# A change to a kernel

A Trainium2 kernel in raw Bass. Each change is traced through the code before it is run; then its result is given, and at the end why.

## The inputs

From the reference program:

~~~python
kernel_name = 'mk_xattn_seq_d1_seqx_r8_e6c2ed'
_drawn_inputs = setup_inputs
def setup_inputs(seed: int=0):
    np.random.seed(seed)
    _w = jnp.asarray
    def _rec_inputs():
        import jax
        import jax.numpy as jnp
        _rk = jax.random.key(seed)
        x = -0.0002928 + 1 * jax.random.normal(jax.random.fold_in(_rk, 1), (16, 100, 128), jnp.float32)
        _lenS = 100 - jax.random.randint(jax.random.fold_in(_rk, 7), (16,), 0, max(1, 100 // 4) + 1, jnp.int32)
        _lenS2 = 1444 - jax.random.randint(jax.random.fold_in(_rk, 8), (16,), 0, max(1, 1444 // 4) + 1, jnp.int32)
        _ctx_1024P = jax.random.normal(jax.random.fold_in(_rk, 11), (16, 16, 128), jnp.float32)
        _ctx_1024c = jax.random.dirichlet(jax.random.fold_in(_rk, 511), 0.3 * jnp.ones((16,), jnp.float32), (16, 1444))
        _ctx_1024t = jnp.einsum('bsk,bkd->bsd', _ctx_1024c, _ctx_1024P)
        _ctx_1024t = _ctx_1024t * jax.lax.rsqrt(jnp.mean(jnp.square(_ctx_1024t)) + 1e-12) * 0.953939
        ctx_1024 = -1.39393e-06 + 0.999914 * (_ctx_1024t + 0.3 * jax.random.normal(jax.random.fold_in(_rk, 611), (16, 1444, 128), jnp.float32))
        return (x, ctx_1024)
    x, ctx_1024 = _rec_inputs()
    def _L0_xattn_setup():
        import jax, jax.numpy as jnp
        import numpy as np
        B, L, D_E = (2, 256, 128)
        H, D_Q = (16, 64)
        EPS = 1e-05
        key = jax.random.key(seed)
        ks = jax.random.split(key, 12)
        s_in = 1.0 / np.sqrt(D_E)
        s_mid = 1.0 / np.sqrt(H * D_Q)
        return {'pre_q': jax.random.normal(ks[0], (B, L, D_E), jnp.float32), 'pre_k': jax.random.normal(ks[1], (B, L, D_E), jnp.float32), 'Wq': jax.random.normal(ks[2], (D_E, H * D_Q), jnp.float32) * s_in, 'bq': jnp.zeros((H * D_Q,), jnp.float32), 'Wk': jax.random.normal(ks[3], (D_E, H * D_Q), jnp.float32) * s_in, 'bk': jnp.zeros((H * D_Q,), jnp.float32), 'Wv': jax.random.normal(ks[4], (D_E, H * D_Q), jnp.float32) * s_in, 'bv': jnp.zeros((H * D_Q,), jnp.float32), 'Wo': jax.random.normal(ks[5], (H * D_Q, D_E), jnp.float32) * s_mid, 'bo': jnp.zeros((D_E,), jnp.float32), 'gamma': jnp.ones((D_E,), jnp.float32), 'beta': jnp.zeros((D_E,), jnp.float32)}
    _L0_xattn_all = _L0_xattn_setup()
    _L0_xattn_in = {k: v for k, v in _L0_xattn_all.items() if k in ('Wq', 'bq', 'Wk', 'bk', 'Wv', 'bv', 'Wo', 'bo', 'gamma', 'beta')}
    del _L0_xattn_all
    return {'x': x, 'ctx_1024': ctx_1024, 'L0_xattn_Wq': _L0_xattn_in['Wq'], 'L0_xattn_bq': _L0_xattn_in['bq'], 'L0_xattn_Wk': _L0_xattn_in['Wk'], 'L0_xattn_bk': _L0_xattn_in['bk'], 'L0_xattn_Wv': _L0_xattn_in['Wv'], 'L0_xattn_bv': _L0_xattn_in['bv'], 'L0_xattn_Wo': _L0_xattn_in['Wo'], 'L0_xattn_bo': _L0_xattn_in['bo'], 'L0_xattn_gamma': _L0_xattn_in['gamma'], 'L0_xattn_beta': _L0_xattn_in['beta']}
def setup_inputs(seed=0):
    import zlib
    import numpy as np
    out = dict(_drawn_inputs(seed))
    spreads = {'L0_xattn_bq': (0.0, 0.417),
     'L0_xattn_bk': (0.0, 0.8),
     'L0_xattn_bv': (0.0, 0.1),
     'L0_xattn_bo': (0.0, 0.1),
     'L0_xattn_gamma': (1.0, 0.2),
     'L0_xattn_beta': (0.0, 0.1)}
    factors = {}
    for name, (base, spread) in spreads.items():
        noise = np.random.default_rng([zlib.crc32(name.encode()), seed]).standard_normal(out[name].shape)
        drawn = base * np.exp(spread * noise) if base else spread * noise
        out[name] = jnp.asarray(drawn.astype(out[name].dtype))
    for name, factor in factors.items():
        out[name] = (out[name] * factor).astype(out[name].dtype)
    return out
~~~

## The kernel

This version passes the check below. Parts that the changes do not touch are left out, as marked.

~~~python
from contextlib import ExitStack
import concourse.bass as bass
from concourse import mybir
ALU = mybir.AluOpType
ACT = mybir.ActivationFunctionType
AX = mybir.AxisListType
F32 = mybir.dt.float32
F16 = mybir.dt.float16
# ... lines 9 to 15 stand in the diff
C_LEAST = 1e-30
NEVER = -1e30
def cross_attention_kernel(nc, x, ctx_in, Wq, bq, Wk, bk, Wv, bv, Wo, bo, gamma, beta, out):
    B, QL, D = x.shape
    KL = ctx_in.shape[1]
    H = Wq.shape[1] // HEAD_DIM
    D_H = H * HEAD_DIM
    PAIRS = H // 2
    ROWS = H * QL
    KT = -(-KL // P)
    KTAIL = KL - (KT - 1) * P
    assert 3 * KTAIL <= P and B % 2 == 0
# ... lines 28 to 38 left out
    TG = 4
    NT = KT // TG
    HG = 4
    NG = H // HG
    XG = 4
    NX = B // XG
    RING = 8
    P32S = 3
    UNSCALES = 4
    SCALE = float(HEAD_DIM) ** -0.5
    G_AT = 1
    G_AT_FIRST = 4
    LOAD_AT = 1
    STORE_AT = 2
# ... lines 53 to 62 stand in the diff
        return first_tile(b) + WHOLE
    def segments(n):
        pair, i = divmod(n, IN_PAIR)
# ... lines 66 to 78 left out
    with ExitStack() as es:
        def sb(name, shape, dt=F32):
            return es.enter_context(nc.sbuf_tensor(name, shape, dt))
        def sem(name):
            return es.enter_context(nc.semaphore(name))
# ... lines 84 to 93 left out
        ident = sb("ident", [P, P])
        early_sb = sb("early_sb", [P, 4, PAIRS, P])
        w_t = [early_sb[:, i] for i in range(3)]
        bv_wide = early_sb[:, 3]
        a16 = early_sb[:, 0:2].rearrange("p i c e -> p (i c e)").bitcast(F16).rearrange(
            "p (h i d) -> p h i d", i=2, d=P)
        x16 = early_sb[:, 2:4].rearrange("p i c e -> p (i c e)").bitcast(F16)[:, 0:2 * B * QL].rearrange(
            "p (b i q) -> p b i q", i=2, q=QL)
        wo_sb = sb("wo_sb", [P, PAIRS, P])
        bv_sb = sb("bv_sb", [P, PAIRS])
        ax_parts = sb("ax_parts", [P, 2, NG])
        ax_max = sb("ax_max", [P, 2])
        ax_top = sb("ax_top", [P, 2])
        ax_un = sb("ax_un", [P, 2])
        ax_scale = sb("ax_scale", [P, 2])
        g_un = sb("g_un", [P, 1])
        rows_sb = sb("rows_sb", [1, 3, P])
# ... lines 111 to 113 left out
        xT = sb("xT", [P, B, QL])
        a_sb = sb("a_sb", [P, H, P])
        m_sb = sb("m_sb", [P, H, P])
        gb_sb = sb("gb_sb", [P, H])
# ... lines 118 to 121 left out
        c_max = sb("c_max", [P, NT + 1])
        c_scaled = sb("c_scaled", [P, KT * D])
        c_top = sb("c_top", [P, 1])
# ... lines 125 to 138 left out
        z = sb("z", [QL, 2, D])
        stats = sb("stats", [QL, 2, 6])
        mv = sb("mv", [QL, 2, 2])
        vpe = sb("vpe", [QL, 2])
        rstd = sb("rstd", [QL, 2])
        mhalf = sb("mhalf", [QL, 1])
        zn = sb("zn", [QL, 2, D])
        zg = sb("zg", [QL, 2, D])
        y = sb("y", [QL, 2, D])
        ps = es.enter_context(nc.psum_tensor("ps", [P, 8, 512], F32))
# ... lines 149 to 158 stand in the diff
        s_zero = sem("key_padding_zeroed")
        s_never = sem("score_padding_set")
        s_bvw = sem("bv_spread")
        s_bqz = sem("bq_pairs_zeroed")
        s_clf = sem("first_context_lo_ready")
        s_gf = sem("first_queries_split")
        s_gb = sem("gb_ready")
        s_fill = sem("prologue_bank_filled")
        s_evd = sem("prologue_bank_emptied_by_vector")
# ... lines 168 to 170 left out
        s_ax = sem("ax_group_max")
        s_axc = sem("ax_partition_max")
        s_axa = sem("ax_max")
        s_axu = sem("ax_unscale_ready")
        s_axs = sem("ax_scale_ready")
        s_16h = sem("ax_hi_ready")
        s_16s = sem("ax_scaled")
# ... lines 178 to 184 stand in the diff
        s_chi = sem("context_hi_ready")
        s_cs = sem("context_scaled")
# ... lines 187 to 192 left out
        s_gv = sem("queries_copied")
        s_part = sem("queries_hi_ready")
        s_gs = sem("queries_split")
# ... lines 196 to 208 left out
        s_z = sem("residual_added")
# ... lines 210 to 212 left out
        s_rd = sem("rstd_ready")
        s_zn = sem("normed_ready")
# ... lines 215 to 236 stand in the diff
        def context_landed(b):
            return 16 * LOADS * (b // 2 + 1)
        def emptied(eng, k):
            if k in BY_VECTOR:
                eng.wait_ge(s_evd, BY_VECTOR.index(k) + 1)
            else:
                eng.wait_ge(s_eva, BY_SCALAR.index(k) + 1)
        def split(bank, n, w):
            return bank[:, 0:n * w].rearrange("p (n w) -> p n w", w=w)
        block = es.enter_context(nc.Block())
        @block.sync
        def _(sp):
            def load_context(b, g):
# ... lines 250 to 252 left out
                sp.dma_start(c_raw[:, par, a:e, :], whole).then_inc(s_c[par], 16)
                if g == NT - 1:
                    tail = ctx_in[b:b + 1, (KT - 1) * P:KL, :].rearrange("o p d -> p o d")
                    for i in range(3):
                        sp.dma_start(c_raw[i * KTAIL:(i + 1) * KTAIL, par, KT - 1:KT, :], tail).then_inc(s_c[par], 16)
            for half in range(2):
                cols = slice(half * D_H // 2, (half + 1) * D_H // 2)
                sp.dma_start(w_raw[0][:, cols], Wq[:, cols]).then_inc(s_w[0][half], 16)
            sp.wait_ge(s_zero, 1)
            for g in range(NT):
                load_context(0, g)
            sp.dma_start(x_sb[:, 0:XG, :], x[0:XG, :, :].rearrange("b q d -> q b d")).then_inc(s_x[0], 16)
            for half in range(2):
                cols = slice(half * D_H // 2, (half + 1) * D_H // 2)
                sp.dma_start(w_raw[2][:, cols], Wv[:, cols]).then_inc(s_w[2][half], 16)
# ... lines 268 to 277 stand in the diff
                if b > 1:
                    sp.wait_ge(s_sc, last_tile(b - 2) + 1)
                sp.dma_start_transpose(ct_hi[:, par, :].rearrange("p (t k) -> p t k", k=P),
                                       c_hi[:, par, :, :].rearrange("p t d -> p (t d)")).then_inc(s_cth[par], 16)
            def transpose_context_lo(b):
                par = b % 2
                if b == 0:
                    sp.wait_ge(s_clf, NT)
                else:
                    sp.wait_ge(s_cl, NT * b)
                if b > 1:
                    sp.wait_ge(s_sc, last_tile(b - 2) + 1)
                sp.dma_start_transpose(ct_lo[:, par, :].rearrange("p (t k) -> p t k", k=P),
                                       c_lo[:, par, :, :].rearrange("p t d -> p (t d)")).then_inc(s_ctl[par], 16)
            def transpose_hi(n):
                par = n % 2
                sp.wait_ge(s_hi, n + 1)
                if n > 1:
                    sp.wait_ge(s_pv, segments_before(n - 1))
                sp.dma_start_transpose(pt_hi[:, par, :, :], p_hi[:, par, 0:(KT - 1) * P]).then_inc(s_th[par], 16)
            def transpose_lo(n):
                par = n % 2
                sp.wait_ge(s_lo, n + 1)
# ... lines 301 to 309 left out
            for n in range(N + 2):
# ... lines 311 to 317 left out
                if LOAD_AT <= r < LOAD_AT + NT and w + 2 < B:
                    if r == LOAD_AT:
                        sp.wait_ge(s_chl, w + 1)
                    load_context(w + 2, r - LOAD_AT)
                if r == CT_HI_AT and w + 1 < B:
                    transpose_context_hi(w + 1)
                if r == CT_LO_AT and w + 1 < B:
# ... lines 325 to 327 left out
            store(B - 2)
            store(B - 1)
            for par in range(2):
                sp.wait_ge(s_out[par], 16 * (B // 2))
# ... lines 332 to 348 stand in the diff
            def project_queries(bank, b, g):
                for c in range(HG):
                    mm = pe.matmul(bank[:, c * QL:(c + 1) * QL], a_sb[:, HG * g + c, :], xT[:, b, :],
                                   start=True, stop=True)
                return mm
            def project_queries_16(bank, b, g):
                for c in range(HG):
                    for a_part, x_part in ((0, 0), (1, 0), (0, 1)):
                        mm = pe.matmul(bank[:, c * QL:(c + 1) * QL], a16[:, HG * g + c, a_part, :], x16[:, b, x_part, :],
                                       start=(a_part + x_part == 0), stop=(x_part == 1))
                return mm
            def project_out(bank, par, heads):
                for h in heads:
                    mm = pe.matmul(bank[0:QL, 0:P], o_t[:, par, h * QL:(h + 1) * QL], m_sb[:, h, :],
                                   start=(h == 0), stop=(h == H - 1), skip_group_check=True)
                return mm
            def transpose_weights(i, half, k):
                bank = take(k)
                pe.wait_ge(s_w[i][half], 16)
                for c in range(4):
                    col = (4 * half + c) * P
                    mm = pe.transpose(bank[:, c * P:(c + 1) * P], w_raw[i][:, col:col + P], ident[:, :])
                mm.then_inc(s_fill, 1)
            def transpose_x(g, k):
                bank = take(k)
                pe.wait_ge(s_x[0 if g == 0 else 1], 16)
                for c in range(XG):
                    mm = pe.transpose(bank[:, c * QL:(c + 1) * QL], x_sb[:, XG * g + c, :], ident[0:QL, 0:QL])
                return mm
            def head_products_by_two(lhs, rhs, g, k):
                even, odd = take(k), take(k + 1)
                for c in range(HG):
                    h = 2 * HG * (g // 2) + 2 * c
                    first = pe.matmul(even[:, c * P:(c + 1) * P], lhs[half_rows(h), h // 2, :],
                                      rhs[half_rows(h), h // 2, :], start=True, stop=True)
                    second = pe.matmul(odd[:, c * P:(c + 1) * P], lhs[half_rows(h + 1), h // 2, :],
                                       rhs[half_rows(h + 1), h // 2, :], start=True, stop=True)
                first.then_inc(s_fill, 1)
                second.then_inc(s_fill, 1)
            def head_products(lhs, rhs, g, k):
                bank = take(k)
                for c, h in enumerate(range(H)[every_other(g)]):
                    mm = pe.matmul(bank[:, c * P:(c + 1) * P], lhs[half_rows(h), h // 2, :],
                                   rhs[half_rows(h), h // 2, :], start=True, stop=True)
                mm.then_inc(s_fill, 1)
            def query_bias(bank):
                pe.wait_ge(s_bq, 32)
                for c in range(PAIRS):
# ... lines 397 to 402 stand in the diff
            for half in range(2):
                for i in range(2):
# ... lines 405 to 424 stand in the diff
                    pe.matmul(bank[:, 0:P], bv_wide[:, c, :], wo_sb[:, c, :], start=(c == 0), stop=False)
                pe.matmul(bank[:, 0:P], ones_row[:, :], rows_sb[:, 0, :], start=False, stop=True)
                pe.matmul(bank[:, P:2 * P], ones_row[:, :], rows_sb[:, 1, :], start=True, stop=True)
# ... lines 428 to 444 stand in the diff
                    if n == first_tile(b):
                        pe.wait_ge(s_cth[b % 2], 16 * (b // 2 + 1))
                    g = (row + rows - 1) // (HG * QL)
                    if b == 0 and g == 0:
                        pe.wait_ge(s_gf, 1)
                    elif row == 0 or g > (row - 1) // (HG * QL):
                        pe.wait_ge(s_gs, NG * b + g)
# ... lines 452 to 455 left out
                for part in range(3):
                    for k in range(3):
                        a, e = KEYW * k, min(KEYW * k + KEYW, KL)
                        for b, row, rows, at in segments(n):
# ... lines 460 to 463 left out
                            mm = pe.matmul(ps[at:at + rows, bank + k, 0:e - a], g, ct, start=(part == 0), stop=(part == 2))
                mm.then_inc(s_sc, 1)
            def weigh(n):
                par = n % 2
                for i, (b, row, rows, at) in enumerate(segments(n)):
# ... lines 469 to 479 left out
                    for t in range(KT):
                        c = c_hi[:, b % 2, t, :] if t < KT - 1 else c_tail[:, b % 2, :]
                        mm = pe.matmul(out_t, c, pt_lo[:, par, t, at:at + rows], start=False, stop=(t == KT - 1))
                    mm.then_inc(s_pv, 1)
# ... lines 484 to 504 stand in the diff
                            pe.wait_ge(s_16, 4)
                        project_queries_16(bank, b, g).then_inc(s_gj, 1)
                g = r - FIN_AT
# ... lines 508 to 514 stand in the diff
                        else:
                            pe.wait_ge(s_z, B - 2)
                        pe.wait_ge(s_ot, SEGS * w)
# ... lines 518 to 536 stand in the diff
                    job(n)
                else:
                    if n == N:
                        pe.wait_ge(s_z, B - 1)
                    pe.wait_ge(s_ot, segments_before(n - LAG))
                    project_out(ps[:, JOB_BANK, :], (B - 1) % 2, range(heads_in(n - LAG - 1) if n > N else 0, heads_in(n - LAG)))
            pe.wait_ge(s_ot, SEGS * B)
            project_out(ps[:, JOB_BANK, :], (B - 1) % 2, range(heads_in(N - 1), H)).then_inc(s_fin, 1)
# ... lines 545 to 564 stand in the diff
            return slice(HG * QL * g, HG * QL * (g + 1))
        def query_group(g):
            return g_raw[:, HG * g:HG * g + HG, :].rearrange("p h q -> p (h q)")
        @block.vector
        def _(dve):
            scaled = lambda o, i, by: dve.tensor_scalar(o, i, by, None, ALU.mult)
            def empty(k):
                empty_prologue(dve, k, s_evd, dve.tensor_copy, scaled)
# ... lines 573 to 575 left out
            dve.memset(ax_parts[:, :, :], 0.0).then_inc(s_axz, 1)
            dve.memset(ones_row[:, :], 1.0).then_inc(s_const, 1)
# ... lines 578 to 590 stand in the diff
                    dve.wait_ge(s_ot, SEGS * (b - UNSCALES + 1))
                un = unscale[:, b % UNSCALES:b % UNSCALES + 1]
                dve.tensor_scalar(un, c_top[:, :], C_LEAST, 1.0 / C_RANGE, ALU.max, ALU.mult).then_inc(s_us, 1)
                dve.wait_ge(s_us, b + 1)
                dve.reciprocal(alpha[:, b % 2:b % 2 + 1], un).then_inc(s_al, 1)
            def copy_queries(b, g, bank):
                heads = slice(HG * g, HG * g + HG)
                by = unscale[:, b % UNSCALES:b % UNSCALES + 1] if b < 3 else g_un_b[:, b % 2:b % 2 + 1]
                return dve.scalar_tensor_tensor(
                    out=g_raw[:, heads, :], in0=split(bank, HG, QL), scalar=by,
# ... lines 601 to 612 stand in the diff
                dve.scalar_tensor_tensor(out=c_lo[:, 0, tiles, :].rearrange("p t d -> p (t d)"),
# ... lines 614 to 621 stand in the diff
                copy_queries(0, g, job_bank(J_G + g)).then_inc(s_evd, 1)
                if g == 1:
                    dve.memset(ps[:, 2, LASTW:KEYW], NEVER).then_inc(s_never, 1)
# ... lines 625 to 637 stand in the diff
                dve.wait_ge(s_axz, 1)
                dve.tensor_reduce(result, data.rearrange("p i d -> p (i d)"), AX.X, ALU.max,
                                  apply_absolute_value=True).then_inc(s_ax, 1)
                if g == 2 * NG - 1:
# ... lines 642 to 654 stand in the diff
                dve.tensor_reduce(nmax[:, n % RING:n % RING + 1], ps[:, bank:bank + 3, 0:KEYW], AX.XY, ALU.max,
                                  negate=True).then_inc(s_nm, 1)
            def row_inverse(n):
                i = n % RING
                dve.wait_ge(s_exp, n + 1)
                dve.tensor_scalar(rsum[:, i:i + 1], psums[:, i:i + 1], 1.0 / P_RANGE, None, ALU.mult).then_inc(s_rs, 1)
                dve.wait_ge(s_rs, n + 1)
                dve.reciprocal(rinv[:, i:i + 1], rsum[:, i:i + 1]).then_inc(s_ri, 1)
            def lo_part(n):
# ... lines 664 to 667 left out
                dve.scalar_tensor_tensor(out=p_lo[:, par, 0:KL], in0=p32[:, n % P32S, 0:KL], scalar=rinv[:, i:i + 1],
                                         in1=p_hi[:, par, 0:KL], op0=ALU.mult, op1=ALU.subtract).then_inc(s_lo, 1)
            def take_queries(b, g):
                dve.wait_ge(s_gj, NG * (b - 1) + g + 1)
                dve.wait_ge(s_gsc, b + 1)
                dve.wait_ge(s_gs, NG * (b - 1) + g)
                copy_queries(b, g, ps[:, JOB_BANK, :]).then_inc(s_gv, 1)
            def take_rows(b):
# ... lines 676 to 680 left out
                dve.tensor_tensor(z[:, par, :], ps[0:QL, JOB_BANK, 0:D], x_sb[:, b, :], ALU.add).then_inc(s_z, 1)
                dve.wait_ge(s_z, b + 1)
# ... lines 683 to 685 left out
            def norm_rows(b):
                par = b % 2
                dve.wait_ge(s_rd, b + 1)
                dve.tensor_scalar(zn[:, par, :], z[:, par, :], mv[:, par, 0:1], rstd[:, par:par + 1], ALU.subtract,
                                  ALU.mult).then_inc(s_zn, 1)
            for n in range(N + 2):
# ... lines 692 to 697 left out
                    row_inverse(n - 1)
                if n >= 2:
# ... lines 700 to 724 stand in the diff
        def _(act):
            for half in range(2):
                cols = slice(half * D_H // 2, (half + 1) * D_H // 2)
                act.dma_start(w_raw[1][:, cols], Wk[:, cols]).then_inc(s_w[1][half], 16)
            act.wait_ge(s_bqz, 1)
            for i in range(2):
                rows = slice(HEAD_DIM * i, HEAD_DIM * i + HEAD_DIM)
                act.dma_start(bq_pairs[rows, :, i:i + 1], bq.rearrange("(c i p o) -> i p c o", i=2, p=HEAD_DIM, o=1)[i],
                              allow_slow_non_contiguous=True).then_inc(s_bq, 16)
            act.wait_ge(s_ident, 1)
            act.activation(table[:, :], ident[:, 0:1], ACT.Exp)
            scaled = lambda o, i, by: act.mul(o, i, by)
            def empty(k):
                empty_prologue(act, k, s_eva, act.copy, scaled)
            def context_hi(b, g):
                if g == 0:
                    act.wait_ge(s_al, b + 1)
                    if b > 1:
                        act.wait_ge(s_pv, SEGS * (b - 1))
# ... lines 744 to 754 stand in the diff
            def exponentials(n):
                i, bank = n % RING, 3 * (n % 2)
# ... lines 757 to 759 left out
                act.activation(p32[:, n % P32S, :].rearrange("p (k w) -> p k w", w=KEYW), ps[:, bank:bank + 3, 0:KEYW],
                               ACT.Exp, bias=nmax[:, i:i + 1], accum_out=psums[:, i:i + 1]).then_inc(s_exp, 1)
            def hi_part(n):
# ... lines 763 to 766 left out
                act.activation(p_hi[:, par, 0:KL], p32[:, n % P32S, 0:KL], ACT.Copy, scale=rinv[:, i:i + 1]).then_inc(s_hi, 1)
# ... lines 768 to 770 left out
                act.activation(p_lo[:, par, KL:KL + 2 * KTAIL].rearrange("p (i k) -> p i k", i=2), tail, ACT.Copy,
                               scale=rinv[:, i:i + 1]).then_inc(s_pt, 1)
            def take_result(n):
                for i, (b, row, rows, at) in enumerate(segments(n)):
# ... lines 775 to 777 left out
                    act.activation(o_t[:, b % 2, row:row + rows], ps[:, O_BANK, at:at + rows], ACT.Copy,
                                   scale=unscale[:, b % UNSCALES:b % UNSCALES + 1]).then_inc(s_ot, 1)
            for n in range(N + LAG):
# ... lines 781 to 786 left out
                if n >= N:
                    continue
# ... lines 789 to 805 stand in the diff
        def _(pool):
            pool.memset(ident[:, :], 0.0).then_inc(s_id0, 1)
            pool.wait_ge(s_id0, 1)
# ... lines 809 to 817 stand in the diff
                if b > 1:
                    pool.wait_ge(s_gv, NG * (b - 2))
                if b > 2:
                    pool.wait_ge(s_axs, 2)
                    pool.tensor_scalar(g_un_b[:, b % 2:b % 2 + 1], g_un[:, :], un, 1.0, ALU.mult, ALU.mult)
                pool.tensor_scalar(gb_b[:, b % 2, :], gb_sb[:, :], un, 1.0, ALU.mult, ALU.mult).then_inc(s_gsc, 1)
            def split_queries(b, g):
                par, cols = b % 2, query_columns(g)
                pool.wait_ge(s_gv, NG * (b - 1) + g + 1)
# ... lines 827 to 829 left out
                pool.wait_ge(s_part, NG * b + g + 1)
                pool.tensor_tensor(g_lo[:, par, cols], query_group(g), g_hi[:, par, cols], ALU.subtract).then_inc(s_gs, 1)
            def context_tail(b):
                par = b % 2
                if b > 1:
                    pool.wait_ge(s_pv, SEGS * (b - 1))
                pool.tensor_copy(c_tail[:, par, :], c_lo[:, par, KT - 1, :]).then_inc(s_tail, 1)
                pool.wait_ge(s_tail, b + 1)
                pool.tensor_copy(c_tail[0:2 * KTAIL, par, :], c_hi[0:2 * KTAIL, par, KT - 1, :]).then_inc(s_chl, 1)
            def context_lo(b):
# ... lines 840 to 850 left out
                pool.wait_ge(s_cl, NT * b)
# ... lines 852 to 858 left out
            def scale_rows(b):
                par = b % 2
                pool.wait_ge(s_zn, b + 1)
                pool.tensor_tensor(zg[:, par, :], zn[:, par, :], rows_b[0:QL, 1, :], ALU.mult).then_inc(s_zg, 1)
# ... lines 863 to 865 left out
                pool.tensor_tensor(y[:, par, :], zg[:, par, :], rows_b[0:QL, 2, :], ALU.add).then_inc(s_y, 1)
            def leave_lo(i, raw, parts, scale):
                n, w = raw.shape[1], raw.shape[2]
                at = c_scaled[:, 0:n * w].rearrange("p (n w) -> p n w", w=w)
                if i:
                    pool.wait_ge(s_16, i)
# ... lines 872 to 890 stand in the diff
                    query_scales(b)
# ... lines 892 to 918 stand in the diff
        'L0_xattn_Wo', 'L0_xattn_bo', 'L0_xattn_gamma', 'L0_xattn_beta']
_OUTS = [((16, 100, 128), 'float32')]
def kernel(**inputs):
# ... lines 922 to 931 left out
    for i, (shape, dtype) in enumerate(_OUTS):
# ... lines 933 to 938 left out
~~~

## The check

Each version is built for the chip and then run in the instruction-level simulator with its race detector on. The run must end, and the outputs must be finite and agree with the reference within bounds. A version can fail by a data race, a semaphore race, a deadlock, NaN or inf, wrong values, a read of memory that it has not written, or a refusal by the build. The simulator fills memory that was never written with NaN and refuses most reads of bytes that still belong to an earlier tile. The race detector takes semaphore waits and drains, with what follows from them, as order. Queue order serves between TensorE's matmuls and transposes, except in the row-tile case below; on another engine it does not order a compute instruction's write after an earlier compute instruction's read, whatever the distance. It also counts as data races, when nothing orders them, two engines on one PSUM bank and 32-partition quadrant, reads included; two matmuls from different row tiles of one tiling mode into one bank and quadrant; and two Pool instructions in which different Q7 cores both read or both write the same 16 partitions, the cores being counted from each operand's start partition. A wait on an engine's compute instruction covers its earlier compute instructions. Most reads of SBUF or PSUM bytes last written under another tensor's name are refused, padding included.

## Change 1, to the kernel above

~~~diff
--- before.py
+++ after.py
@@ -9,7 +9,6 @@
 P = 128
 HEAD_DIM = 64
 EPS = 1e-5
-RMAX = bass.bass_isa.ReduceOp.max
 C_RANGE = 2.0 ** 5
 AX_RANGE = 2.0 ** 14
 P_RANGE = 2.0 ** 14
@@ -53,10 +52,10 @@
     CHI_AT = 5
     FIN_AT = 6
     CMAX_AT = 8
-    CT_HI_AT = 9
-    CT_LO_AT = 10
+    CT_HI_AT = 6
+    CT_LO_AT = 7
     ROWS_AT = 10
-    NORM_AT = 11
+    TOP_AT = 11
     def first_tile(b):
         return IN_PAIR * (b // 2) + MIXED * (b % 2)
     def last_tile(b):
@@ -149,10 +148,14 @@
         O_BANK, JOB_BANK = 6, 7
         s_w = [[sem(f"w_loaded{i}_{half}") for half in range(2)] for i in range(3)]
         s_small = sem("small_loaded")
+        s_wo = sem("wo_loaded")
         s_x = [sem(f"x_loaded{i}") for i in range(2)]
         s_c = [sem(f"context_loaded{i}") for i in range(2)]
         s_bq = sem("bq_loaded")
         s_bvl = sem("bv_loaded")
+        s_top = sem("context_max_spread")
+        s_axt = sem("ax_max_spread")
+        s_ctop = sem("context_max_on_every_partition")
         s_const = sem("constants_set")
         s_id0 = sem("identity_zeroed")
         s_ident = sem("identity_ready")
@@ -178,7 +181,6 @@
         s_16 = sem("ax_split")
         s_am = sem("context_group_max")
         s_cm = sem("context_partition_max")
-        s_ca = sem("context_max")
         s_us = sem("unscale_ready")
         s_al = sem("alpha_ready")
         s_gsc = sem("query_scales_ready")
@@ -215,22 +217,23 @@
         s_zg = sem("gamma_applied")
         s_y = sem("y_ready")
         s_out = [sem(f"stored{i}") for i in range(2)]
-        J_A0, J_X, J_A1 = 4, 6, 7
+        J_A, J_X = 4, 8
         J_G = 9
-        J_V = J_G + NG
-        J_X1 = J_V + 2
-        J_X3 = J_X1 + 2
-        J_R = J_X3 + 1
-        J_M = J_R + 1
-        N_PRO = J_M + NG
-        BY_SCALAR = [1, 3, J_A0 + 1, J_A1 + 1, J_V, J_V + 1, J_X1 + 1, J_M + 1, J_M + 3]
+        J_V0, J_X1, J_V1, J_X2, J_M0, J_X3 = range(J_G + NG, J_G + NG + 6)
+        J_M1, J_M2, J_M3, J_R = range(J_X3 + 1, J_X3 + 5)
+        N_PRO = J_R + 1
+        J_M = (J_M0, J_M1, J_M2, J_M3)
+        BY_SCALAR = [1, 3, J_A + 1, J_A + 2, J_A + 3, J_X, J_V0, J_X1, J_V1, J_M0, J_M1, J_M3]
         BY_VECTOR = [k for k in range(N_PRO) if k not in BY_SCALAR]
-        ONCE = {0: J_V, 1: J_V + 1, 2: J_X1, 3: J_X1 + 1, 8: J_X3, 9: J_R, 10: J_M, 11: J_M + 1, 12: J_M + 2, 17: J_M + 3}
+        ONCE = {0: (J_V0, J_X1), 1: (J_V1, J_X2), 2: (J_M0, J_X3), 8: (J_M1,), 9: (J_M2,), 10: (J_M3,), 17: (J_R,)}
+        FIRST_TOP = 3
+        PARTS_AT = 3
+        AX_AT = 12
+        A16_AT = 13
+        X16_AT = 18
         WARM_UP = 12
         def job_bank(k):
-            return ps[:, k % 8 if k < J_V else O_BANK if k < J_X3 else JOB_BANK, :]
-        def a_group(k):
-            return k - J_A0 if k < J_X else 2 + k - J_A1
+            return ps[:, k % 8 if k < J_V0 else O_BANK if k in (J_V0, J_V1, J_M0) else JOB_BANK, :]
         def every_other(g):
             first = g // 2 * 2 * HG + g % 2
             return slice(first, first + 2 * HG - 1, 2)
@@ -268,10 +271,6 @@
             for g in range(NT):
                 load_context(1, g)
             sp.dma_start(x_sb[:, XG:B, :], x[XG:B, :, :].rearrange("b q d -> q b d")).then_inc(s_x[1], 16)
-            sp.dma_start(wo_sb[:, :, :], Wo.rearrange("(c p) o -> p c o", p=P)).then_inc(s_small, 16)
-            sp.dma_start(bv_sb[:, :], bv.rearrange("(c p) -> p c", p=P), allow_slow_non_contiguous=True).then_inc(s_bvl, 16)
-            for i, r in enumerate((bo, gamma, beta)):
-                sp.dma_start(rows_sb[:, i, :], r.rearrange("(o d) -> o d", o=1)).then_inc(s_small, 16)
             def transpose_context_hi(b):
                 par = b % 2
                 sp.wait_ge(s_chi, NT * (b + 1))
@@ -332,17 +331,11 @@
         @block.tensor
         def _(pe):
             def take(k):
-                if k >= J_X3:
-                    if k == J_X3:
-                        pe.wait_ge(s_gv, NG)
-                    elif k == J_M + 3:
-                        pe.wait_ge(s_gv, 2 * NG)
-                    else:
-                        emptied(pe, k - 1)
-                elif k > J_V:
-                    emptied(pe, k - 1)
-                elif 8 <= k < J_V:
-                    emptied(pe, k - 8)
+                if k == J_M1:
+                    pe.wait_ge(s_gv, NG)
+                elif k >= 8:
+                    emptied(pe, {J_V0: J_A + 2, J_X1: J_A + 3, J_V1: J_V0, J_X2: J_X1, J_M0: J_V1, J_X3: J_X2,
+                                 J_M2: J_M1, J_M3: J_M2, J_R: J_M3}.get(k, k - 8))
                 return job_bank(k)
             def half_rows(h):
                 return slice(HEAD_DIM * (h % 2), HEAD_DIM * (h % 2) + HEAD_DIM)
@@ -397,6 +390,16 @@
                     mm = pe.matmul(bank[:, XG * QL + 2 * c:XG * QL + 2 * c + 2], w_t[1][:, c, :], bq_pairs[:, c, :],
                                    start=True, stop=True)
                 return mm
+            def spread(column):
+                return column.to_broadcast([P, P])
+            def spread_context_max(bank, b):
+                pe.wait_ge(s_cm, b + 1)
+                pe.matmul(bank[:, 0:P], spread(c_max[:, NT:NT + 1]), ident[:, :], start=True, stop=True).then_inc(s_top, 1)
+            def spread_ax_max(bank):
+                pe.wait_ge(s_axc, 1)
+                for i in range(2):
+                    mm = pe.matmul(bank[:, i * P:(i + 1) * P], spread(ax_max[:, i:i + 1]), ident[:, :], start=True, stop=True)
+                mm.then_inc(s_axt, 1)
             pe.wait_ge(s_ident, 1)
             for _ in range(WARM_UP):
                 pe.transpose(ps[:, JOB_BANK, 0:P], ident[:, :], ident[:, :])
@@ -405,20 +408,22 @@
                     transpose_weights(i, half, 2 * half + i)
             for k in range(4):
                 emptied(pe, k)
-            head_products_by_two(w_t[0], w_t[1], 0, J_A0)
-            transpose_x(0, J_X)
-            query_bias(job_bank(J_X)).then_inc(s_fill, 1)
-            head_products_by_two(w_t[0], w_t[1], 2, J_A1)
-            for k in (J_A0, J_A0 + 1, J_X):
+            head_products_by_two(w_t[0], w_t[1], 0, J_A)
+            query_bias(take(J_X))
+            head_products_by_two(w_t[0], w_t[1], 2, J_A + 2)
+            transpose_x(0, J_X).then_inc(s_fill, 1)
+            spread_context_max(job_bank(J_G + 2), 0)
+            for k in (J_A, J_A + 1, J_X):
                 emptied(pe, k)
             for g in range(NG):
                 if g == 2:
-                    emptied(pe, J_A1)
-                    emptied(pe, J_A1 + 1)
+                    emptied(pe, J_A + 2)
+                    emptied(pe, J_A + 3)
+                    pe.wait_ge(s_ctop, 1)
                 project_queries(take(J_G + g), 0, g).then_inc(s_fill, 1)
             def bias_rows(k):
                 bank = take(k)
-                pe.wait_ge(s_small, 16 * 4)
+                pe.wait_ge(s_small, 16 * 3)
                 pe.wait_ge(s_const, 1)
                 pe.wait_ge(s_bvw, 1)
                 for c in range(PAIRS):
@@ -428,17 +433,19 @@
                 pe.matmul(bank[:, 2 * P:3 * P], ones_row[:, :], rows_sb[:, 2, :], start=True,
                           stop=True).then_inc(s_fill, 1)
             def once(k):
-                if k < J_X1:
-                    transpose_weights(2, k - J_V, k)
+                if k in (J_V0, J_V1):
+                    transpose_weights(2, 0 if k == J_V0 else 1, k)
+                elif k in J_M:
+                    if k == J_M0:
+                        emptied(pe, J_V0)
+                        emptied(pe, J_V1)
+                        pe.wait_ge(s_wo, 16)
+                    head_products(w_t[2], wo_sb, J_M.index(k), k)
                 elif k == J_R:
+                    pe.wait_ge(s_gv, 2 * NG)
                     bias_rows(k)
-                elif k >= J_M:
-                    if k == J_M:
-                        for v in range(J_V, J_X1):
-                            emptied(pe, v)
-                    head_products(w_t[2], wo_sb, k - J_M, k)
                 else:
-                    transpose_x(k - J_X1 + 1, k).then_inc(s_fill, 1)
+                    transpose_x(1 + (J_X1, J_X2, J_X3).index(k), k).then_inc(s_fill, 1)
             def scores(n):
                 bank = 3 * (n % 2)
                 for b, row, rows, at in segments(n):
@@ -484,21 +491,23 @@
             def job(n):
                 w, r = window(n)
                 bank = ps[:, JOB_BANK, :]
-                if n in ONCE:
-                    once(ONCE[n])
+                for k in ONCE.get(n, ()):
+                    once(k)
+                if n == FIRST_TOP:
+                    emptied(pe, J_X3)
+                    spread_context_max(bank, 1)
+                if n == AX_AT:
+                    pe.wait_ge(s_ctop, 3)
+                    spread_ax_max(bank)
                 b, g = w + 1, r - (G_AT if w else G_AT_FIRST)
                 if 0 <= g < NG and b < B:
                     if g > 0:
                         pe.wait_ge(s_gv, NG * (b - 1) + g)
                     elif b == 2:
-                        emptied(pe, J_M + 2)
-                    elif b > 2:
-                        pe.wait_ge(s_z, b - 2)
-                    if b == 1:
-                        emptied(pe, J_G + NG - 1)
+                        pe.wait_ge(s_axu, 1)
+                    else:
+                        pe.wait_ge(s_ctop, b + 1)
                     if b < 3:
-                        if g == 0 and b == 1:
-                            emptied(pe, J_X)
                         project_queries(bank, b, g).then_inc(s_gj, 1)
                     else:
                         if b == 3 and g == 0:
@@ -508,7 +517,8 @@
                 if 0 <= g < NG and w > 0:
                     if g == 0:
                         if w == 1:
-                            for k in range(J_M, J_M + NG):
+                            emptied(pe, J_R)
+                            for k in J_M:
                                 emptied(pe, k)
                         if b < B:
                             pe.wait_ge(s_gv, NG * b)
@@ -518,19 +528,25 @@
                     mm = project_out(bank, (w - 1) % 2, range(HG * g, HG * (g + 1)))
                     if g == NG - 1:
                         mm.then_inc(s_fin, 1)
+                if r == TOP_AT and w + 2 < B:
+                    if w > 0:
+                        pe.wait_ge(s_z, w)
+                    else:
+                        emptied(pe, J_M3)
+                    spread_context_max(bank, w + 2)
             def heads_in(n):
                 return (HALF + P * (n - first_tile(B - 1) - 1)) // QL
             for n in range(N + LAG):
                 if n < N:
                     if n == 0:
-                        for k in (J_G, J_G + 1):
+                        for k in (J_X, J_G, J_G + 1):
                             emptied(pe, k)
                     if n == 1:
-                        for k in (J_A0 + 1, J_G + 2, J_G + 3):
+                        for k in (J_A + 1, J_G + 2, J_G + 3):
                             emptied(pe, k)
                     scores(n)
                 if n == LAG:
-                    emptied(pe, J_X3 - 1)
+                    emptied(pe, J_M0)
                 if n >= LAG:
                     weigh(n - LAG)
                 if n < N:
@@ -545,20 +561,21 @@
         def empty_prologue(eng, k, s_done, copy, scaled):
             eng.wait_ge(s_fill, k + 1)
             bank = job_bank(k)
-            if k < J_A0:
+            if k < J_A:
                 last = copy(w_t[k % 2][:, 4 * (k // 2):4 * (k // 2) + 4, :], split(bank, 4, P))
+            elif k < J_X:
+                last = scaled(a_sb[:, every_other(k - J_A), :], split(bank, HG, P), SCALE)
             elif k == J_X:
                 last = copy(xT[:, 0:XG, :], split(bank, XG, QL))
-            elif k < J_G:
-                last = scaled(a_sb[:, every_other(a_group(k)), :], split(bank, HG, P), SCALE)
-            elif k < J_X1:
-                last = copy(w_t[2][:, 4 * (k - J_V):4 * (k - J_V) + 4, :], split(bank, 4, P))
+            elif k in (J_V0, J_V1):
+                half = 0 if k == J_V0 else 4
+                last = copy(w_t[2][:, half:half + 4, :], split(bank, 4, P))
             elif k == J_R:
                 last = copy(rows_b[:, :, :], split(bank, 3, P))
-            elif k >= J_M:
-                last = scaled(m_sb[:, every_other(k - J_M), :], split(bank, HG, P), 1.0 / P_RANGE)
+            elif k in J_M:
+                last = scaled(m_sb[:, every_other(J_M.index(k)), :], split(bank, HG, P), 1.0 / P_RANGE)
             else:
-                g = k - J_X1 + 1
+                g = 1 + (J_X1, J_X2, J_X3).index(k)
                 last = copy(xT[:, XG * g:XG * g + XG, :], split(bank, XG, QL))
             last.then_inc(s_done, 1)
         def query_columns(g):
@@ -578,13 +595,17 @@
             def context_max(b, g):
                 if g == 0:
                     dve.wait_ge(s_c[b % 2], context_landed(b))
+                    if b > 0:
+                        dve.wait_ge(s_top, b)
                 dve.tensor_reduce(c_max[:, g:g + 1], c_raw[:, b % 2, TG * g:TG * g + TG, :].rearrange("p t d -> p (t d)"),
                                   AX.X, ALU.max, apply_absolute_value=True).then_inc(s_am, 1)
                 if g == NT - 1:
                     dve.wait_ge(s_am, NT * b + NT)
                     dve.tensor_reduce(c_max[:, NT:NT + 1], c_max[:, 0:NT], AX.X, ALU.max).then_inc(s_cm, 1)
-            def context_scale(b):
-                dve.wait_ge(s_ca, b + 1)
+            def context_scale(b, bank):
+                dve.wait_ge(s_top, b + 1)
+                dve.tensor_reduce(c_top[:, :], bank[:, 0:P], AX.X, ALU.max).then_inc(s_ctop, 1)
+                dve.wait_ge(s_ctop, b + 1)
                 if b > 1:
                     dve.wait_ge(s_chl, b - 1)
                 if b >= UNSCALES:
@@ -601,12 +622,10 @@
                     in1=gb_b[:, b % 2, heads].unsqueeze(2).to_broadcast([P, HG, QL]), op0=ALU.mult, op1=ALU.add)
             empty(0)
             empty(2)
+            empty(J_A)
             for g in range(NT):
                 context_max(0, g)
-            empty(J_A0)
-            empty(J_X)
-            dve.tensor_scalar(gb_sb[:, :], job_bank(J_X)[:, XG * QL:XG * QL + H], SCALE, None, ALU.mult).then_inc(s_gb, 1)
-            context_scale(0)
+            context_scale(0, job_bank(J_G + 2))
             for g in range(NT):
                 tiles = slice(TG * g, TG * g + TG)
                 dve.wait_ge(s_chi, g + 1)
@@ -614,8 +633,6 @@
                                          in0=c_raw[:, 0, tiles, :].rearrange("p t d -> p (t d)"), scalar=alpha[:, 0:1],
                                          in1=c_hi[:, 0, tiles, :].rearrange("p t d -> p (t d)"),
                                          op0=ALU.mult, op1=ALU.subtract).then_inc(s_clf, 1)
-                if g == 0:
-                    empty(J_A1)
             dve.wait_ge(s_gsc, 1)
             for g in range(NG):
                 dve.wait_ge(s_fill, J_G + g + 1)
@@ -625,13 +642,14 @@
                     dve.wait_ge(s_part, 1)
                     dve.tensor_tensor(g_lo[:, 0, query_columns(0)], query_group(0), g_hi[:, 0, query_columns(0)],
                                       ALU.subtract).then_inc(s_gf, 1)
-            emptied(dve, J_A0 + 1)
+            emptied(dve, J_A + 1)
             dve.memset(ps[:, 5, LASTW:KEYW], NEVER).then_inc(s_never, 1)
             def parts_max(g):
                 if g < NG:
                     data, result = a_sb[:, HG * g:HG * g + HG, :], ax_parts[:, 0, g:g + 1]
-                    for k in (J_A0, J_A0 + 1, J_A1, J_A1 + 1):
-                        emptied(dve, k)
+                    if g == 0:
+                        for k in range(J_A, J_A + 4):
+                            emptied(dve, k)
                 else:
                     data, result = x_sb[:, XG * (g - NG):XG * (g - NG) + XG, :], ax_parts[0:QL, 1, g - NG:g - NG + 1]
                     dve.wait_ge(s_x[1], 16)
@@ -642,13 +660,13 @@
                     dve.wait_ge(s_ax, 2 * NG)
                     dve.tensor_reduce(ax_max[:, :], ax_parts[:, :, :], AX.X, ALU.max).then_inc(s_axc, 1)
             def parts_scale():
+                dve.wait_ge(s_axt, 1)
+                dve.tensor_reduce(ax_top[:, :], split(ps[:, JOB_BANK, :], 2, P), AX.X, ALU.max).then_inc(s_axa, 1)
                 dve.wait_ge(s_axa, 1)
                 dve.tensor_scalar(ax_un[:, :], ax_top[:, :], C_LEAST, 1.0 / AX_RANGE, ALU.max, ALU.mult).then_inc(s_axu, 1)
                 dve.wait_ge(s_axu, 1)
                 dve.tensor_tensor(g_un[:, :], ax_un[:, 0:1], ax_un[:, 1:2], ALU.mult).then_inc(s_axs, 1)
                 dve.reciprocal(ax_scale[:, :], ax_un[:, :]).then_inc(s_axs, 1)
-            for g in range(NG):
-                parts_max(g)
             def row_max(n):
                 bank = 3 * (n % 2)
                 dve.wait_ge(s_sc, n + 1)
@@ -700,25 +718,26 @@
                     lo_part(n - 2)
                 if n >= N:
                     continue
-                if ONCE.get(n) in BY_VECTOR:
-                    empty(ONCE[n])
+                for k in ONCE.get(n, ()):
+                    if k in BY_VECTOR:
+                        empty(k)
                 if n < NT:
                     context_max(1, n)
-                elif n == NT:
-                    context_scale(1)
+                elif n == FIRST_TOP:
+                    context_scale(1, ps[:, JOB_BANK, :])
                 if CMAX_AT <= r < CMAX_AT + NT and w + 2 < B:
                     context_max(w + 2, r - CMAX_AT)
                 g = r - (G_AT if w else G_AT_FIRST)
                 if 0 <= g < NG and w + 1 < B:
                     take_queries(w + 1, g)
-                if 11 <= n < 11 + NG:
-                    parts_max(NG + n - 11)
-                elif n == 16:
+                if PARTS_AT <= n < PARTS_AT + 2 * NG:
+                    parts_max(n - PARTS_AT)
+                elif n == AX_AT:
                     parts_scale()
-                if r == NORM_AT and w > 0:
+                if r == TOP_AT and w > 0:
                     norm_rows(w - 1)
-                if r == NORM_AT and w + 2 < B:
-                    context_scale(w + 2)
+                if r == TOP_AT and w + 2 < B:
+                    context_scale(w + 2, ps[:, JOB_BANK, :])
             take_rows(B - 1)
             norm_rows(B - 1)
         @block.scalar
@@ -744,11 +763,11 @@
                 tiles = slice(TG * g, TG * g + TG)
                 act.activation(c_hi[:, b % 2, tiles, :], c_raw[:, b % 2, tiles, :], ACT.Copy,
                                scale=alpha[:, b % 2:b % 2 + 1]).then_inc(s_chi, 1)
-            for k in (1, 3, J_A0 + 1):
+            for k in (1, 3, J_A + 1, J_A + 2, J_A + 3, J_X):
                 empty(k)
+            act.activation(gb_sb[:, :], job_bank(J_X)[:, XG * QL:XG * QL + H], ACT.Copy, scale=SCALE).then_inc(s_gb, 1)
             for g in range(NT):
                 context_hi(0, g)
-            empty(J_A1 + 1)
             for g in range(NG):
                 emptied(act, J_G + g)
                 act.copy(g_hi[:, 0, query_columns(g)], query_group(g)).then_inc(s_part, 1)
@@ -789,17 +808,19 @@
                 w, r = window(n)
                 if CHI_AT <= r < CHI_AT + NT and w + 1 < B:
                     context_hi(w + 1, r - CHI_AT)
-                if ONCE.get(n) in BY_SCALAR:
-                    empty(ONCE[n])
-                if 17 <= n < 17 + NG:
-                    g = n - 17
+                for k in ONCE.get(n, ()):
+                    if k in BY_SCALAR:
+                        empty(k)
+                if A16_AT <= n < A16_AT + NG:
+                    g = n - A16_AT
                     act.wait_ge(s_axs, 2)
                     act.activation(a16[:, HG * g:HG * g + HG, 0, :], a_sb[:, HG * g:HG * g + HG, :], ACT.Copy,
                                    scale=ax_scale[:, 0:1]).then_inc(s_16h, 1)
-                elif 17 + NG <= n < 17 + NG + NX:
-                    g = n - 17 - NG
-                    for k in range(J_X1, N_PRO):
-                        emptied(act, k)
+                elif X16_AT <= n < X16_AT + NX:
+                    g = n - X16_AT
+                    if g == 0:
+                        for k in range(J_V0, N_PRO):
+                            emptied(act, k)
                     act.activation(x16[:, XG * g:XG * g + XG, 0, :], xT[:, XG * g:XG * g + XG, :], ACT.Copy,
                                    scale=ax_scale[:, 1:2]).then_inc(s_16h, 1)
         @block.gpsimd
@@ -809,9 +830,11 @@
             pool.affine_select(out=ident[:, :], in_=ident[:, :], compare_op=ALU.not_equal, fill=1.0, base=0,
                                pattern=[[-1, P]], channel_multiplier=1).then_inc(s_ident, 1)
             pool.memset(c_raw[:, :, KT - 1, :], 0.0).then_inc(s_zero, 1)
-            def context_top(b):
-                pool.wait_ge(s_cm, b + 1)
-                pool.partition_all_reduce(c_top[:, :], c_max[:, NT:NT + 1], P, RMAX).then_inc(s_ca, 1)
+            pool.wait_ge(s_x[0], 16)
+            pool.dma_start(wo_sb[:, :, :], Wo.rearrange("(c p) o -> p c o", p=P)).then_inc(s_wo, 16)
+            pool.dma_start(bv_sb[:, :], bv.rearrange("(c p) -> p c", p=P), allow_slow_non_contiguous=True).then_inc(s_bvl, 16)
+            for i, r in enumerate((bo, gamma, beta)):
+                pool.dma_start(rows_sb[:, i, :], r.rearrange("(o d) -> o d", o=1)).then_inc(s_small, 16)
             def query_scales(b):
                 un = unscale[:, b % UNSCALES:b % UNSCALES + 1]
                 pool.wait_ge(s_al, b + 1)
@@ -872,19 +895,17 @@
                 pool.tensor_scalar(at, raw, scale, 1.0, ALU.mult, ALU.mult).then_inc(s_16s, 1)
                 pool.wait_ge(s_16s, i + 1)
                 pool.tensor_tensor(parts[:, :, 1, :], at, parts[:, :, 0, :], ALU.subtract).then_inc(s_16, 1)
-            context_top(0)
             pool.wait_ge(s_gb, 1)
             query_scales(0)
-            pool.wait_ge(s_clf, NT)
-            context_tail(0)
             for g in range(1, NG):
                 cols = query_columns(g)
                 pool.wait_ge(s_part, g + 1)
                 pool.tensor_tensor(g_lo[:, 0, cols], query_group(g), g_hi[:, 0, cols], ALU.subtract).then_inc(s_gs, 1)
+            pool.wait_ge(s_clf, NT)
+            context_tail(0)
             pool.wait_ge(s_bvl, 16)
             pool.tensor_copy(bv_wide[:, :, :],
                              bv_sb[:, :].unsqueeze(2).to_broadcast([P, PAIRS, P])).then_inc(s_bvw, 1)
-            context_top(1)
             for w in range(B):
                 b = w + 1
                 if b < B:
@@ -892,27 +913,26 @@
                     for g in range(NG):
                         split_queries(b, g)
                     if w == 1:
-                        pool.wait_ge(s_axc, 1)
-                        pool.partition_all_reduce(ax_top[:, :], ax_max[:, :], P, RMAX).then_inc(s_axa, 1)
+                        pool.wait_ge(s_16h, NG)
+                        for i in range(2):
+                            heads = slice(i * H // 2, (i + 1) * H // 2)
+                            leave_lo(i, a_sb[:, heads, :], a16[:, heads], ax_scale[:, 0:1])
+                        pool.wait_ge(s_16, 2)
                     context_lo(b)
                     if w == 1:
                         emptied(pool, J_R)
                         emptied(pool, J_X3)
+                        pool.wait_ge(s_ax, 2 * NG)
                         pool.tensor_tensor(x_sb[:, :, :], x_sb[:, :, :], rows_b[0:QL, 0:1, :].to_broadcast([QL, B, D]),
                                            ALU.add).then_inc(s_xres, 1)
+                        pool.wait_ge(s_16h, NG + NX)
+                        for i in range(2):
+                            batches = slice(i * B // 2, (i + 1) * B // 2)
+                            leave_lo(2 + i, xT[:, batches, :], x16[:, batches], ax_scale[:, 1:2])
+                        pool.wait_ge(s_16, 4)
                 if w > 0:
                     inverse_deviation(w - 1)
-                if w + 2 < B:
-                    context_top(w + 2)
-                if w > 0:
                     scale_rows(w - 1)
-                if w == 1:
-                    pool.wait_ge(s_16h, NG + NX)
-                    for i in range(2):
-                        heads, batches = slice(i * H // 2, (i + 1) * H // 2), slice(i * B // 2, (i + 1) * B // 2)
-                        leave_lo(2 * i, a_sb[:, heads, :], a16[:, heads], ax_scale[:, 0:1])
-                        leave_lo(2 * i + 1, xT[:, batches, :], x16[:, batches], ax_scale[:, 1:2])
-                    pool.wait_ge(s_16, 4)
             inverse_deviation(B - 1)
             scale_rows(B - 1)
 _INS = ['x', 'ctx_1024', 'L0_xattn_Wq', 'L0_xattn_bq', 'L0_xattn_Wk', 'L0_xattn_bk', 'L0_xattn_Wv', 'L0_xattn_bv',
~~~

### Trace

1. The hunks, in order.
- `RMAX` is dropped. `CT_HI_AT` and `CT_LO_AT` move to 6 and 7; `TOP_AT` = 11 replaces `NORM_AT`.
- Semaphores `s_wo`, `s_top`, `s_axt`, `s_ctop` come in and `s_ca` goes.
- Prologue jobs are renumbered: `J_A` 4–7, `J_X` 8, `J_G` 9–12, then V0 13, X1 14, V1 15, X2 16, M0 17, X3 18, M1 19, M2 20, M3 21, R 22. `ONCE` holds tuples.
- Wo, bv and row loads move from SP to Pool.
- `take` gets new waits, and `spread_*` matmuls replace Pool's all-reduces.
- `once`, `job`, `empty_prologue`, `context_max`, `context_scale`, `parts_max` and `parts_scale` follow.
- `gb_sb` moves to the scalar engine, and a16/x16 splitting moves to tiles 13–16 and 18–21.
- Pool splits A before `context_lo(2)` and x after it.

2. Counts. The fill order on TensorE is 0–3, 4, 5, 6, 7, 8 (`query_bias` carries no increment; the transpose does), 9–12, then 13, 14 | 15, 16 | 17, 18 | 19 | 20 | 21 | 22. This is index order, so `s_fill >= k + 1` means job k. Scalar empties run 1, 3, 5, 6, 7, 8, 13, 14, 15, 17, 19, 21, the order of `BY_SCALAR`. Vector runs 0, 2, 4, 9–12, 16, 18, 20, 22, the order of `BY_VECTOR`. Both match.

3. Prologue banks. Job 8 uses bank 0 after `emptied(0)`; jobs 6 and 7 use banks 6 and 7. Is bank 0 overwritten before `gb_sb` reads columns 400:416? `empty(J_X)` increments before that read, so `emptied(J_X)` at n = 0 does not cover it. The chain does: `s_gb` → Pool `query_scales(0)` → `s_gsc` → vector `copy_queries(0, 0)` → `s_evd` → TensorE `emptied(J_G)` before `scores(0)`. The read is ordered.

4. First spread. Bank 3 (11 % 8) was drained through `emptied(3)`. `spread_context_max` waits `s_cm >= 1`; the product with `ident` puts all 128 maxima on every partition. Vector waits `s_top`, reduces, and increments `s_ctop`. `project_queries` g = 2 writes bank 3 only after `s_ctop >= 1`. The operands are SBUF in, PSUM out, and a free-dimension step of 0 leaves dim 0 as the partition step.

5. `c_max` reuse. Vector rewrites column 0 for batch b only after `s_top >= b`. That spread waited for `s_cm >= b`, so both vector's own earlier reduce and TensorE's read are ended. `c_top` is rewritten after `s_us` of the previous batch was waited for. No write-after-read remains open.

6. Window boundary. `window` is left out. The old job at n = 17 waited `s_gv >= 8`, which needs all of batch 2's queries taken; that is possible only if window 1 starts at n = 12. `LAG` is left out too: the old `emptied(pe, J_X3 - 1)` at n == LAG named a job issued at n = 3, so LAG is at least 4. Could the new `emptied(pe, J_M0)` stand ahead of its job? J_M0 is issued in `job(2)`, so no.

7. Bank 6. V0 waits 6, V1 waits V0, M0 waits V1, and `weigh` waits M0. M0 also waits for `s_wo` and both halves of V. Each M job uses heads of one parity, so one row tile, and M1, M2, M3 are parted by emptied waits.

8. Bank 7, first windows:
- n = 0: X1 after job 7; n = 1: X2 after X1; n = 2: X3 after X2.
- n = 3: spread after `emptied(J_X3)`, vector `s_ctop` = 2.
- n = 4–7: batch 1, first after `s_ctop >= 2`, the rest after `s_gv`.
- n = 8: M1 after `s_gv >= 4`; 9: M2; 10: M3.
- n = 11: spread 2 after `emptied(J_M3)`; `s_ctop` = 3.
- n = 12: `spread_ax_max` after `s_ctop >= 3`.
- n = 13: batch 2 after `s_axu`, which follows `s_axa`, the end of the read.
- n = 17: bias rows after `s_gv >= 8`; n = 18: `project_out` after `emptied(J_R)`.

9. Bank 7, later. At r = 11 the spread for w + 2 waits `s_z >= w`, so `take_rows(w - 1)` has read. The next queries wait `s_ctop >= b + 1`. For b = 15 that is 16, reached in window 13. In windows 14 and 15 no spread is issued, and the final projections wait on `s_z`. Even windows hold 12 tiles, r = 0..11, so `TOP_AT` is always reached.

10. AX chain. `parts_max` runs at n = 3..10 and `s_axc` fires at n = 10. x group 0 waits only `s_x[1]` by name, but vector already waited on fills past job 8, whose transpose waited `s_x[0]`. The reduce of `[P, 2, 128]` gives `[P, 2]`; rows 100–127 of the x column are zero from the memset. The scales are ready at n = 12, before the scalar engine's n = 13.

11. Aliases in `early_sb`. a16 covers `w_t[0]` and `w_t[1]`; every TensorE read of them precedes fill 9, which the scalar engine waited for. x16 covers `w_t[2]` and `bv_wide`; at n = 18 the scalar engine waits for jobs 13–22, J_R included, so the last readers are ended. All are views of one tensor name.

12. `c_scaled`. Pool's `leave_lo(0)` follows `context_lo(1)`, with `pool.wait_ge(s_cl, NT * b)` printed as that function's wait (its neighbours are left out). The new `s_16 >= 2` wait guards `context_lo(2)` against the A split. `leave_lo(2)` comes after `s_cl`, and `leave_lo(3)` after `s_16 >= 3`. `s_16h >= 4` can mean only A, since one engine increments it in order. x_sb is rewritten after `s_ax >= 8` and `emptied(J_X3)`, ending the maxima and transposes.

13. Does the earlier context transposition close a cycle? In window 0 SP stands at n = 6 until scalar n = 7 has made part 2, then at n = 7 until Pool ends `context_lo(1)`, which needs `s_gv >= 4` from vector n = 7. TensorE at n = 7 weighs at most tile 3, whose transposes SP has issued if its loop of `N + 2` trips lags by one and two; those lines are left out. In window 1 Pool first needs `s_16h >= 4`, from scalar n = 13–16, ahead of n = 19. Pool's wait for `s_16h >= 8` comes after `context_lo(2)`, and `s_zn` is made at n = 23. No cycle appears.

14. Pool DMAs. `s_small` receives 3 × 16 = 48, the value waited for; Wo and bv have their own semaphores. These are plain copies, so transposes beside them need no order: the Trainium skill's DMA page restricts only transposing streams on different queues. Pool's wait on `s_x[0]` follows `s_zero`, which SP needs, so it cannot lock.

15. Weighing. No fault was found. The riskiest new accesses are the `gb_sb` read of bank 0 and the spreads among other jobs, most of them in the shared bank 7; the chain through `s_gsc` and the waits listed in steps 4, 8 and 9 close them. The remaining risk lies in unprinted SP and Pool waits. The forecast is a pass.

Verdict before the run: it passes the check (chance of passing: 82 in 100).

### Result

The version passed the check. It also gave the right result on a Trainium2 chip.

## Why change 1 passed

A near version failed with a data race:

~~~text
PsumBankConflict: PSUM bank conflict (core 0): PE WRITE(ps) and the earlier DVE READ(ps) both use PSUM bank 7, partitions 0-31, and nothing orders them: the earlier instruction is DVE instruction #70 and engine PE is only synchronized with DVE instructions through #64.
[cut]
~~~

From that version to this one:

~~~diff
--- before.py
+++ after.py
@@ -332,7 +332,9 @@
         def _(pe):
             def take(k):
-                if k >= 8:
+                if k == J_M1:
+                    pe.wait_ge(s_gv, NG)
+                elif k >= 8:
                     emptied(pe, {J_V0: J_A + 2, J_X1: J_A + 3, J_V1: J_V0, J_X2: J_X1, J_M0: J_V1, J_X3: J_X2,
-                                 J_M1: J_X3, J_M2: J_M1, J_M3: J_M2, J_R: J_M3}.get(k, k - 8))
+                                 J_M2: J_M1, J_M3: J_M2, J_R: J_M3}.get(k, k - 8))
                 return job_bank(k)
             def half_rows(h):
~~~

The place where the version could most easily have broken is bank 7 at n = 8, where `once(J_M1)` overwrites the bank that batch 1's queries used at n = 4–7. Vector reads each of those four groups in `copy_queries`, to whose instruction `take_queries` attaches the increment of `s_gv`. TensorE's own waits there, `pe.wait_ge(s_gv, NG * (b - 1) + g)`, reach only 3, so the read of group 3 is still open. In the passing version `take` closes it: `if k == J_M1: pe.wait_ge(s_gv, NG)` waits for 4.

The near version mapped `J_M1: J_X3` instead. X3 is emptied at n = 2, before the queries, so the wait says nothing about group 3. Its message fits: TensorE writes bank 7, the earlier access is a Vector read, and TensorE is synchronized with Vector only through #64 while the read is #70. The pair is likely `head_products` for J_M1 against `copy_queries(1, 3, ...)`; the message names no source line.

The rule comes from the message, and the Trainium skill's PSUM page agrees: two engines on one bank and quadrant need an order, reads included, since the hardware does not arbitrate. The near version on a chip: not run.

The trace in hindsight. Step 8 decided it: "n = 8: M1 after `s_gv >= 4`" is exactly the wait that the near version lacked, though step 15 puts the `gb_sb` read and the spreads first.

Step 6: "possible only if window 1 starts at n = 12" is too strong; that wait alone gives 12 at the latest. Step 14: "restricts only transposing streams on different queues" is false; the page also bars transposes beside remote writes, which this kernel does not show.

Steps 6, 9, 12 and 13 rest partly on left-out lines (`window`, `LAG`, the loops of SP and the bodies of Pool functions). The pass settles for the simulator that no deadlock or unordered access lies there; the chip run separately gave the right result.

To carry over. When jobs that share a PSUM bank are reordered, check that each writer waits for the last reader now placed before it: here the wait on J_X3 says nothing of the four query groups in between, and TensorE's other waits cover only the first three.
